# First full kernel: layernorm, a top-k-masked gated projection and a routed mixture of experts, written with explicit engine programs and semaphores

A Trainium2 kernel in raw Bass, reviewed for correctness before it was run.

## The reference

~~~python
import numpy as np
import jax
import jax.numpy as jnp
def _softmax(x, axis=-1):
    return jax.nn.softmax(x, axis=axis)
def _gelu(x):
    return jax.nn.gelu(x, approximate=True)
def _silu(x):
    return jax.nn.silu(x)
def _sigmoid(x):
    return jax.nn.sigmoid(x)
def _layernorm(x, axis=-1, eps=1e-05):
    m = jnp.mean(x, axis=axis, keepdims=True)
    v = jnp.var(x, axis=axis, keepdims=True)
    return (x - m) / jnp.sqrt(v + eps)
def _scatter_add(tgt, idx, src, axis=0):
    return tgt.at[idx].add(src)
def _segment_sum(src, seg, n):
    return jax.ops.segment_sum(src, seg, n)
kernel_name = 'mk_recurrent_d1_jaxref_r8_0770d9'
def setup_inputs(seed: int=0):
    np.random.seed(seed)
    _w = jnp.asarray
    def _L0_attn_setup():
        import jax, jax.numpy as jnp
        import numpy as np
        K_FACTOR = 0.5
        key = jax.random.key(seed)
        k1, k2, k3, k4 = jax.random.split(key, 4)
        B, S, H, I = (1, 256, 512, 1376)
        x = jax.random.normal(k1, (B, S, H), dtype=jnp.float32)
        w_gate = jax.random.normal(k2, (I, H), dtype=jnp.float32) * 0.02
        w_up = jax.random.normal(k3, (I, H), dtype=jnp.float32) * 0.02
        w_down = jax.random.normal(k4, (H, I), dtype=jnp.float32) * 0.02
        return {'x': x, 'w_gate': w_gate, 'w_up': w_up, 'w_down': w_down}
    _L0_attn_in = _L0_attn_setup()
    def _L0_ffn_setup():
        import jax, jax.numpy as jnp
        import numpy as np
        DIM = 512
        INTER = 128
        E = 16
        GROUPS = 4
        LIM = 2
        K = 2
        SHARED_INTER = 2 * INTER
        SCALE = 1.0
        key = jax.random.key(seed)
        ks = jax.random.split(key, 16)
        def n(k, shape, s=0.02):
            return jax.random.normal(k, shape, jnp.float32) * s
        return {'x': jax.random.normal(ks[0], (1, 256, DIM), jnp.float32), 'router_w': n(ks[1], (DIM, E)), 'router_b': n(ks[2], (E,)), 'router_bias': n(ks[3], (E,), 1.0), 'ew1': n(ks[4], (E, DIM, INTER)), 'eb1': n(ks[5], (E, INTER)), 'ew2': n(ks[6], (E, DIM, INTER)), 'eb2': n(ks[7], (E, INTER)), 'ew3': n(ks[8], (E, INTER, DIM)), 'eb3': n(ks[9], (E, DIM)), 'sw1': n(ks[10], (DIM, SHARED_INTER)), 'sb1': n(ks[11], (SHARED_INTER,)), 'sw2': n(ks[12], (DIM, SHARED_INTER)), 'sb2': n(ks[13], (SHARED_INTER,)), 'sw3': n(ks[14], (SHARED_INTER, DIM)), 'sb3': n(ks[15], (DIM,))}
    _L0_ffn_in = _L0_ffn_setup()
    _d = {'L0_attn_x': _L0_attn_in['x'], 'L0_attn_w_gate': _L0_attn_in['w_gate'], 'L0_attn_w_up': _L0_attn_in['w_up'], 'L0_attn_w_down': _L0_attn_in['w_down'], 'L0_ffn_router_w': _L0_ffn_in['router_w'], 'L0_ffn_router_b': _L0_ffn_in['router_b'], 'L0_ffn_router_bias': _L0_ffn_in['router_bias'], 'L0_ffn_ew1': _L0_ffn_in['ew1'], 'L0_ffn_eb1': _L0_ffn_in['eb1'], 'L0_ffn_ew2': _L0_ffn_in['ew2'], 'L0_ffn_eb2': _L0_ffn_in['eb2'], 'L0_ffn_ew3': _L0_ffn_in['ew3'], 'L0_ffn_eb3': _L0_ffn_in['eb3'], 'L0_ffn_sw1': _L0_ffn_in['sw1'], 'L0_ffn_sb1': _L0_ffn_in['sb1'], 'L0_ffn_sw2': _L0_ffn_in['sw2'], 'L0_ffn_sb2': _L0_ffn_in['sb2'], 'L0_ffn_sw3': _L0_ffn_in['sw3'], 'L0_ffn_sb3': _L0_ffn_in['sb3']}
    _x0 = _d['L0_attn_x']
    _d['L0_attn_x'] = jax.random.normal(jax.random.fold_in(jax.random.key(seed), 1), (4, 256, 512), dtype=_x0.dtype)
    del _x0
    return _d
def reference(L0_attn_x, L0_attn_w_gate, L0_attn_w_up, L0_attn_w_down, L0_ffn_router_w, L0_ffn_router_b, L0_ffn_router_bias, L0_ffn_ew1, L0_ffn_eb1, L0_ffn_ew2, L0_ffn_eb2, L0_ffn_ew3, L0_ffn_eb3, L0_ffn_sw1, L0_ffn_sb1, L0_ffn_sw2, L0_ffn_sb2, L0_ffn_sw3, L0_ffn_sb3):
    def _L0_attn_ref(x, w_gate, w_up, w_down):
        import jax, jax.numpy as jnp
        import numpy as np
        K_FACTOR = 0.5
        s = jax.nn.silu(jnp.einsum('bsh,ih->bsi', x, w_gate))
        B, S, I = s.shape
        k = int(K_FACTOR * I)
        _, idx = jax.lax.top_k(-jnp.abs(s), k)
        flat = s.reshape(B * S, I)
        rows = jnp.arange(B * S)[:, None]
        flat = flat.at[rows, idx.reshape(B * S, k)].set(0.0)
        s = flat.reshape(B, S, I)
        s = s * jnp.einsum('bsh,ih->bsi', x, w_up)
        return jnp.einsum('bsi,hi->bsh', s, w_down)
    def _L0_ffn_ref(x, router_w, router_b, router_bias, ew1, eb1, ew2, eb2, ew3, eb3, sw1, sb1, sw2, sb2, sw3, sb3):
        import jax, jax.numpy as jnp
        import numpy as np
        DIM = 512
        INTER = 128
        E = 16
        GROUPS = 4
        LIM = 2
        K = 2
        SHARED_INTER = 2 * INTER
        SCALE = 1.0
        shape = x.shape
        xt = x.reshape(-1, DIM)
        T = xt.shape[0]
        logits = xt @ router_w + router_b
        scores = jax.nn.softmax(logits.astype(jnp.float32), axis=-1) + router_bias
        g = scores.reshape(T, GROUPS, E // GROUPS)
        _, gidx = jax.lax.top_k(g.max(axis=-1), LIM)
        keep = jnp.zeros((T, GROUPS), bool).at[jnp.arange(T)[:, None], gidx].set(True)
        masked = jnp.where(keep[:, :, None], g, -jnp.inf).reshape(T, E)
        _, idx = jax.lax.top_k(masked, K)
        vals = (jnp.take_along_axis(scores, idx, axis=1) * SCALE).astype(x.dtype)
        gate = jnp.zeros((T, E), x.dtype).at[jnp.arange(T)[:, None], idx].add(vals)
        def step(y, p):
            w1, b1, w2, b2, w3, b3, ge = p
            h = jax.nn.silu(xt @ w1 + b1) * (xt @ w2 + b2)
            return (y + ge[:, None] * (h @ w3 + b3), None)
        y, _ = jax.lax.scan(step, jnp.zeros_like(xt), (ew1, eb1, ew2, eb2, ew3, eb3, gate.T))
        z = jax.nn.silu(xt @ sw1 + sb1) * (xt @ sw2 + sb2) @ sw3 + sb3
        return (y + z).reshape(shape)
    x = L0_attn_x
    xn = _layernorm(x, axis=-1)
    s = _L0_attn_ref(xn, L0_attn_w_gate, L0_attn_w_up, L0_attn_w_down)
    g = _silu(_L0_ffn_ref(xn, L0_ffn_router_w, L0_ffn_router_b, L0_ffn_router_bias, L0_ffn_ew1, L0_ffn_eb1, L0_ffn_ew2, L0_ffn_eb2, L0_ffn_ew3, L0_ffn_eb3, L0_ffn_sw1, L0_ffn_sb1, L0_ffn_sw2, L0_ffn_sb2, L0_ffn_sw3, L0_ffn_sb3))
    x = x + s * g
    return x
_drawn_inputs = setup_inputs
def setup_inputs(seed=0):
    import zlib
    import numpy as np
    out = dict(_drawn_inputs(seed))
    spreads = {}
    factors = {}
    for name, (base, spread) in spreads.items():
        noise = np.random.default_rng([zlib.crc32(name.encode()), seed]).standard_normal(out[name].shape)
        drawn = base * np.exp(spread * noise) if base else spread * noise
        out[name] = jnp.asarray(drawn.astype(out[name].dtype))
    for name, factor in factors.items():
        out[name] = (out[name] * factor).astype(out[name].dtype)
    return out
~~~

## The kernel

A first version; none has passed the check yet.

The kernel normalises 1024 tokens, computes the gate projection, and finds each token's 688th smallest |silu| by a 31-step bit search on VectorE. Those search steps run inside the expert loop. Tokens are sorted into 31 expert slot tiles through a scattered index list, so each tile needs only one expert's weights. Buffers are double-buffered and heavily aliased to fit SBUF, and hand-counted semaphores order all engines and DMA queues.

~~~python
from contextlib import ExitStack
import concourse.bass as bass
from concourse import mybir
F32 = mybir.dt.float32
BF16 = mybir.dt.bfloat16
I32 = mybir.dt.int32
ALU = mybir.AluOpType
ACT = mybir.ActivationFunctionType
AX_X = mybir.AxisListType.X
P = 128
EPS = 1e-5
GROUPS, GROUP_LIMIT, TOP_K = 4, 2, 2
KEEP_FACTOR = 0.5
BIG = 3e38
BANK = 512
def gated_block_kernel(nc, x, w_gate_t, w_up_t, w_down_t, router_w, router_b, router_bias, expert_w,
                       expert_b3, shared_w12, shared_b12, shared_w3, shared_b3, out):
    T, H = x.shape
    I = w_gate_t.shape[1]
    E = router_w.shape[1]
    M = P
    SM = shared_w3.shape[0]
    NT = T // P
    HC = H // P
    IC = -(-I // P)
    I_LAST = I - (IC - 1) * P
    SC = SM // P
    N_DROP = int(KEEP_FACTOR * I)
    PER_GROUP = E // GROUPS
    SLOT_TILES = T * TOP_K // P + E - 1
    SLOTS = SLOT_TILES * P
    EW = expert_w.shape[1]
    W3_AT = 2 * HC * M
    B_AT = W3_AT + H
    PIECES = [(a, min(a + BANK, I)) for a in range(0, I, BANK)]
    NP_ = len(PIECES)
    BITS = 31
    CHUNKS = [(k * P, min((k + 1) * P, I)) for k in range(IC)]
    assert H == BANK and SLOT_TILES == BITS and SLOT_TILES % 2 == 1 and expert_w.shape[0] == E * P
    with ExitStack() as ctx:
        def sb(name, shape, dt=F32):
            return ctx.enter_context(nc.sbuf_tensor(name, shape, dt))
        def sem(name):
            return ctx.enter_context(nc.semaphore(name))
        bank = [ctx.enter_context(nc.psum_tensor(f"bank{i}", [P, BANK], F32)) for i in range(8)]
        xn_rows = nc.dram_tensor("xn_rows", [T, H], F32).ap()
        slot_token_dram = nc.dram_tensor("slot_token_dram", [SLOTS, 1], I32).ap()
        slot_y = nc.dram_tensor("slot_y", [SLOTS, H], F32).ap()
        wgd = sb("wgd", [P, max(HC * I, IC * H)])
        wg = wgd[:, 0:HC * I].rearrange("p (k n) -> p k n", k=HC)
        wd = wgd[:, 0:IC * H].rearrange("p (k n) -> p k n", k=IC)
        wu = sb("wu", [P, HC, I])
        sw12 = sb("sw12", [P, 2 * HC, SM])
        sw3 = sb("sw3", [P, SC, H])
        sb12 = sb("sb12", [P, 2 * SC])
        rw = sb("rw", [P, HC, E])
        b3_all = sb("b3_all", [E + 1, H])
        rb_all = sb("rb_all", [P, 2, E])
        ew = sb("ew", [P, 2, EW])
        x_in = sb("x_in", [P, 2, H])
        xn = sb("xn", [P, 2, H])
        xnT = sb("xnT", [P, HC, T])
        s = sb("s", [P, NT, I])
        mag = sb("mag", [P, NT, I])
        shT = sb("shT", [P, SC, T])
        gateT = sb("gateT", [E + 1, T])
        ident = sb("ident", [P, P])
        before = sb("before", [P, P])
        ones = sb("ones", [P, P])
        zero1 = sb("zero1", [P, 1])
        stats = sb("stats", [P, 2, 6])
        mv = sb("mv", [P, 2, 2])
        ln = sb("ln", [P, 2, 4])
        sc_t = sb("sc_t", [P, NT, E])
        spare = mag[:, NT - 1, :]
        table = lambda n: spare[:, n * NT * E:(n + 1) * NT * E].rearrange("p (t e) -> p t e", t=NT)
        ex_t = table(0)
        tmp_t = sb("tmp_t", [P, NT, E])
        msk_t = table(1)
        pick = [sb(f"pick{k}", [P, NT, E]) for k in range(TOP_K)]
        hits = sb("hits", [P, NT, E])
        pos_t = table(2)
        tot_t = table(3)
        run_t = sb("run_t", [P, E])
        tiles_i = sb("tiles_i", [P, E], I32)
        tiles_f = sb("tiles_f", [P, E])
        tiles_end = sb("tiles_end", [P, E])
        first_tile = sb("first_tile", [P, E])
        gm = sb("gm", [P, NT, GROUPS])
        gtmp = sb("gtmp", [P, NT, GROUPS])
        gpick = [sb(f"gpick{k}", [P, NT, GROUPS]) for k in range(GROUP_LIMIT)]
        red = sb("red", [P, NT])
        red2 = sb("red2", [P, NT])
        val = [sb(f"val{k}", [P, NT]) for k in range(TOP_K)]
        gates = sb("gates", [P, NT, E + 1])
        rank_e = sb("rank_e", [P, E])
        iota_j = sb("iota_j", [P, SLOT_TILES])
        iota_i = sb("iota_i", [P, SLOT_TILES], I32)
        te_cmp = spare[:, 4 * NT * E:4 * NT * E + SLOT_TILES * E].rearrange("p (j e) -> p j e", e=E)
        te_f = sb("te_f", [P, SLOT_TILES])
        tile_expert = sb("tile_expert", [P, SLOT_TILES], I32)
        slot_f = sb("slot_f", [P, NT])
        slot_of = [sb(f"slot_of{k}", [P, NT], I32) for k in range(TOP_K)]
        slot_blk = sb("slot_blk", [P, NT], I32)
        slot_bf = sb("slot_bf", [P, NT])
        list_at = [sb(f"list_at{k}", [P, NT], I32) for k in range(TOP_K)]
        token_no = sb("token_no", [P, NT], I32)
        zero_list = sb("zero_list", [P, SLOT_TILES], I32)
        slot_token = sb("slot_token", [P, SLOT_TILES], I32)
        token_col = sb("token_col", [P, 2], I32)
        cnt = sb("cnt", [P, NT])
        thr = sb("thr", [P, NT], I32)
        cand = sb("cand", [P, NT], I32)
        add = sb("add", [P, NT], I32)
        bit_f = sb("bit_f", [P, 1])
        bit_i = sb("bit_i", [P, 1], I32)
        need = sb("need", [P, NT])
        junk = sb("junk", [P, I], BF16)
        xg = sw12[:, 0:HC, :].rearrange("p k n -> p (k n)").rearrange("p (b h) -> p b h", b=2)
        xgT = sw12[:, HC:2 * HC, :].rearrange("p k n -> p (k n)").rearrange("p (b h) -> p b h", b=2)
        sil = sb("sil", [P, 2, P])
        hT = sb("hT", [P, 2, P])
        y_sb = sb("y_sb", [P, 2, H])
        ssil = y_sb
        tie = ew[:, 0, 0:I]
        sdT = ew[:, 1, 0:IC * P]
        yk = [xg, xgT]
        mix, g = xn[:, 0, :], xn[:, 1, :]
        o_sb = y_sb
        names = """const_ready x_loaded router_loaded gate_w_loaded shared_loaded up_w_loaded down_w_loaded
            ln_stat ln_root xn_ready xn_stored xnT_psum xnT_ready logits_ready exp_in exp_out picks_ready
            rank_ready gates_ready gateT_psum gateT_ready lists_ready list_zeroed list_scattered list_loaded
            gate_psum s_ready mag_ready shared_psum ssil_ready shT_ready
            ew_loaded0 ew_loaded1 xg_loaded0 xg_loaded1 token_copied xgT_psum xgT_ready h_psum sil_ready hT_ready
            y_psum y_ready y_stored0 y_stored1 masked_ready
            up_psum su_ready sdT_psum sdT_ready down_psum z_psum yk_loaded0 yk_loaded1
            x_again mix_ready g_ready o_ready out_stored dve_step""".split()
        S = {n: sem(n) for n in names}
        ew_loaded = [S["ew_loaded0"], S["ew_loaded1"]]
        xg_loaded = [S["xg_loaded0"], S["xg_loaded1"]]
        y_stored = [S["y_stored0"], S["y_stored1"]]
        yk_loaded = [S["yk_loaded0"], S["yk_loaded1"]]
        block = ctx.enter_context(nc.Block())
        @block.sync
        def _(sp):
            for t in range(NT):
                if t >= 2:
                    sp.wait_ge(S["xn_ready"], t - 1)
                sp.dma_start(x_in[:, t % 2, :], x[t * P:(t + 1) * P, :]).then_inc(S["x_loaded"], 16)
                if t == 1:
                    sp.dma_start(rw[:], router_w.rearrange("(k p) e -> p k e", p=P)).then_inc(S["router_loaded"], 16)
                    sp.dma_start(rb_all[:, 0, :], router_b.broadcast_to([P, E])).then_inc(S["router_loaded"], 16)
                    sp.dma_start(rb_all[:, 1, :], router_bias.broadcast_to([P, E])).then_inc(S["router_loaded"], 16)
                    sp.dma_start(wg, w_gate_t.rearrange("(k p) n -> p k n", p=P)).then_inc(S["gate_w_loaded"], 16)
                if t >= 1:
                    sp.wait_ge(S["xn_ready"], t)
                    sp.dma_start(xn_rows[(t - 1) * P:t * P, :], xn[:, (t - 1) % 2, :]).then_inc(S["xn_stored"], 16)
            sp.wait_ge(S["xn_ready"], NT)
            sp.dma_start(xn_rows[(NT - 1) * P:NT * P, :], xn[:, (NT - 1) % 2, :]).then_inc(S["xn_stored"], 16)
            sp.dma_start(sw12[:], shared_w12.rearrange("(k p) n -> p k n", p=P)).then_inc(S["shared_loaded"], 16)
            sp.dma_start(sw3[:], shared_w3.rearrange("(k p) n -> p k n", p=P)).then_inc(S["shared_loaded"], 16)
            sp.dma_start(sb12[:], shared_b12).then_inc(S["shared_loaded"], 16)
            sp.dma_start(b3_all[0:E, :], expert_b3).then_inc(S["shared_loaded"], 16)
            sp.dma_start(b3_all[E:E + 1, :], shared_b3).then_inc(S["shared_loaded"], 16)
            sp.dma_start(wu[:], w_up_t.rearrange("(k p) n -> p k n", p=P)).then_inc(S["up_w_loaded"], 16)
            def load_expert(j, buf):
                e = sp.value_load(tile_expert[0:1, bass.ds(j, 1)], min_val=0, max_val=E - 1)
                sp.dma_start(ew[:, buf, :], expert_w[bass.ds(e * P, P), :]).then_inc(ew_loaded[buf], 16)
            def store_y(j, buf):
                sp.wait_ge(S["y_ready"], j + 1)
                sp.dma_start(slot_y[bass.ds(j * P, P), :], y_sb[:, buf, :]).then_inc(y_stored[buf], 16)
            sp.wait_ge(S["lists_ready"], 1)
            load_expert(0, 0)
            load_expert(1, 1)
            with sp.Fori(0, (SLOT_TILES - 3) // 2) as i:
                for b in range(2):
                    store_y(i * 2 + b, b)
                    load_expert(i * 2 + b + 2, b)
            store_y(SLOT_TILES - 3, 0)
            load_expert(SLOT_TILES - 1, 0)
            store_y(SLOT_TILES - 2, 1)
            store_y(SLOT_TILES - 1, 0)
            sp.wait_ge(S["gate_psum"], NT * NP_)
            sp.dma_start(wd[:, 0:IC - 1, :], w_down_t[0:(IC - 1) * P, :].rearrange("(k p) n -> p k n", p=P)
                         ).then_inc(S["down_w_loaded"], 16)
            sp.dma_start(wd[0:I_LAST, IC - 1, :], w_down_t[(IC - 1) * P:I, :]).then_inc(S["down_w_loaded"], 16)
            for t in range(NT):
                if t >= 2:
                    sp.wait_ge(S["o_ready"], t - 1)
                sp.dma_start(x_in[:, t % 2, :], x[t * P:(t + 1) * P, :]).then_inc(S["x_again"], 16)
                if t >= 1:
                    sp.wait_ge(S["o_ready"], t)
                    sp.dma_start(out[(t - 1) * P:t * P, :], o_sb[:, (t - 1) % 2, :]).then_inc(S["out_stored"], 16)
            sp.wait_ge(S["o_ready"], NT)
            sp.dma_start(out[(NT - 1) * P:NT * P, :], o_sb[:, (NT - 1) % 2, :]).then_inc(S["out_stored"], 16)
            sp.wait_ge(S["out_stored"], 16 * NT)
            sp.wait_ge(y_stored[0], 16 * ((SLOT_TILES + 1) // 2))
            sp.wait_ge(y_stored[1], 16 * (SLOT_TILES // 2))
        @block.gpsimd
        def _(pool):
            pool.memset(ident[:], 0.0).then_inc(S["const_ready"], 1)
            pool.memset(ones[:], 1.0).then_inc(S["const_ready"], 1)
            pool.memset(zero1[:], 0.0).then_inc(S["const_ready"], 1)
            pool.memset(zero_list[:], 0).then_inc(S["const_ready"], 1)
            pool.iota(token_no[:], [[P, NT]], base=0, channel_multiplier=1).then_inc(S["const_ready"], 1)
            pool.iota(iota_i[:], [[1, SLOT_TILES]], base=0, channel_multiplier=0).then_inc(S["const_ready"], 1)
            pool.memset(gates[:, :, E:E + 1], 1.0).then_inc(S["const_ready"], 1)
            pool.wait_ge(S["const_ready"], 7)
            pool.affine_select(out=ident[:], in_=ident[:], compare_op=ALU.not_equal, fill=1.0, base=0,
                               pattern=[[-1, P]], channel_multiplier=1).then_inc(S["const_ready"], 1)
            pool.affine_select(out=before[:], in_=ones[:], compare_op=ALU.is_gt, fill=0.0, base=0,
                               pattern=[[1, P]], channel_multiplier=-1).then_inc(S["const_ready"], 1)
            list_view = slot_token_dram.rearrange("(p j) a -> p (j a)", p=P)
            pool.dma_start(list_view, zero_list[:]).then_inc(S["list_zeroed"], 16)
            pool.wait_ge(S["list_zeroed"], 16)
            pool.wait_ge(S["lists_ready"], 1)
            for t in range(NT):
                for k in range(TOP_K):
                    pool.indirect_dma_start(
                        out=slot_token_dram, out_offset=bass.IndirectOffsetOnAxis(ap=list_at[k][:, t:t + 1], axis=0),
                        in_=token_no[:, t:t + 1], in_offset=None).then_inc(S["list_scattered"], 16)
            pool.wait_ge(S["list_scattered"], 16 * NT * TOP_K)
            pool.dma_start(slot_token[:], list_view).then_inc(S["list_loaded"], 16)
            pool.wait_ge(S["list_loaded"], 16)
            pool.wait_ge(S["xn_stored"], 16 * NT)
            def gather_tokens(j, buf):
                pool.tensor_copy(token_col[:, buf:buf + 1], slot_token[:, bass.ds(j, 1)]).then_inc(S["token_copied"], 1)
                pool.wait_ge(S["token_copied"], j + 1)
                pool.indirect_dma_start(
                    out=xg[:, buf, :], out_offset=None, in_=xn_rows,
                    in_offset=bass.IndirectOffsetOnAxis(ap=token_col[:, buf:buf + 1], axis=0)
                ).then_inc(xg_loaded[buf], 16)
            pool.wait_ge(S["shared_psum"], 4 * SC)
            gather_tokens(0, 0)
            gather_tokens(1, 1)
            with pool.Fori(0, (SLOT_TILES - 3) // 2) as i:
                for b in range(2):
                    pool.wait_ge(S["xgT_psum"], i * 2 + b + 1)
                    gather_tokens(i * 2 + b + 2, b)
            pool.wait_ge(S["xgT_psum"], SLOT_TILES - 2)
            gather_tokens(SLOT_TILES - 1, 0)
            pool.wait_ge(y_stored[0], 16 * ((SLOT_TILES + 1) // 2))
            pool.wait_ge(y_stored[1], 16 * (SLOT_TILES // 2))
            for t in range(NT):
                if t >= 2:
                    pool.wait_ge(S["mix_ready"], t - 1)
                for k in range(TOP_K):
                    pool.indirect_dma_start(
                        out=yk[k][:, t % 2, :], out_offset=None, in_=slot_y,
                        in_offset=bass.IndirectOffsetOnAxis(ap=slot_of[k][:, t:t + 1], axis=0)
                    ).then_inc(yk_loaded[t % 2], 16)
        @block.scalar
        def _(act):
            for t in range(NT + 1):
                if t < NT:
                    act.wait_ge(S["ln_stat"], t + 1)
                    nc.scalar.activation(ln[:, t % 2, 1:2], ln[:, t % 2, 0:1], ACT.Sqrt).then_inc(S["ln_root"], 1)
                if t >= 1:
                    act.wait_ge(S["xnT_psum"], t)
                    nc.scalar.activation(xnT[:, :, (t - 1) * P:t * P],
                                         bank[6 + (t - 1) % 2][:].rearrange("p (k m) -> p k m", k=HC),
                                         ACT.Copy).then_inc(S["xnT_ready"], 1)
            act.wait_ge(S["exp_in"], 1)
            nc.scalar.activation(ex_t, tmp_t[:], ACT.Exp).then_inc(S["exp_out"], 1)
            for t in range(NT):
                for c, (a, b) in enumerate(PIECES):
                    act.wait_ge(S["gate_psum"], t * NP_ + c + 1)
                    nc.scalar.activation(s[:, t, a:b], bank[c][:, 0:b - a], ACT.Silu).then_inc(S["s_ready"], 1)
            act.wait_ge(S["shared_loaded"], 16 * 5)
            for u in range(2 * SC):
                c = u // 2
                act.wait_ge(S["shared_psum"], 2 * u + 1)
                if u >= 2:
                    act.wait_ge(S["shT_ready"], u - 1)
                nc.scalar.activation(ssil[:, u % 2, :], bank[(3, 6)[u % 2]][:], ACT.Silu,
                                     bias=sb12[:, c:c + 1]).then_inc(S["ssil_ready"], 1)
            def copy_xgT(j, buf):
                act.wait_ge(S["xgT_psum"], j + 1)
                nc.scalar.activation(xgT[:, buf, :], bank[buf][:], ACT.Copy).then_inc(S["xgT_ready"], 1)
            def silu_h(j, buf):
                act.wait_ge(S["h_psum"], j + 1)
                nc.scalar.activation(sil[:, buf, :], bank[2 + buf][:, 0:P], ACT.Silu,
                                     bias=ew[:, buf, B_AT:B_AT + 1]).then_inc(S["sil_ready"], 1)
            copy_xgT(0, 0)
            with act.Fori(0, (SLOT_TILES - 1) // 2) as i:
                for b in range(2):
                    copy_xgT(i * 2 + b + 1, 1 - b)
                    silu_h(i * 2 + b, b)
            silu_h(SLOT_TILES - 1, 0)
            act.wait_ge(S["gate_psum"], NT * NP_)
            for t in range(NT):
                for q in range(3):
                    n = min(4, IC - 4 * q)
                    act.wait_ge(S["sdT_psum"], 3 * t + q + 1)
                    nc.scalar.activation(sdT[:, 4 * q * P:(4 * q + n) * P], bank[3 + q][:, 0:n * P],
                                         ACT.Copy).then_inc(S["sdT_ready"], 1)
                act.wait_ge(S["mix_ready"], t + 1)
                nc.scalar.activation(g, mix, ACT.Silu).then_inc(S["g_ready"], 1)
        @block.vector
        def _(dve):
            V = nc.vector
            steps = [0]
            def step(ins):
                steps[0] += 1
                ins.then_inc(S["dve_step"], 1)
                dve.wait_ge(S["dve_step"], steps[0])
            dve.wait_ge(S["const_ready"], 9)
            for t in range(NT):
                b = t % 2
                dve.wait_ge(S["x_loaded"], 16 * (t + 1))
                step(V.bn_stats(stats[:, b, :], x_in[:, b, :]))
                step(V.bn_aggr(mv[:, b, :], stats[:, b, :]))
                V.tensor_scalar(ln[:, b, 0:1], mv[:, b, 1:2], EPS, None, ALU.add).then_inc(S["ln_stat"], 1)
                dve.wait_ge(S["ln_root"], t + 1)
                step(V.reciprocal(ln[:, b, 1:2], ln[:, b, 1:2]))
                step(V.tensor_tensor(ln[:, b, 2:3], ln[:, b, 1:2], ln[:, b, 1:2], ALU.mult))
                step(V.tensor_tensor(ln[:, b, 2:3], ln[:, b, 2:3], ln[:, b, 0:1], ALU.mult))
                step(V.tensor_scalar(ln[:, b, 2:3], ln[:, b, 2:3], -0.5, 1.5, ALU.mult, ALU.add))
                step(V.tensor_tensor(ln[:, b, 3:4], ln[:, b, 1:2], ln[:, b, 2:3], ALU.mult))
                if t >= 2:
                    dve.wait_ge(S["xn_stored"], 16 * (t - 1))
                    dve.wait_ge(S["xnT_psum"], t - 1)
                V.tensor_scalar(xn[:, b, :], x_in[:, b, :], mv[:, b, 0:1], ln[:, b, 3:4], ALU.subtract,
                                ALU.mult).then_inc(S["xn_ready"], 1)
            dve.wait_ge(S["router_loaded"], 16 * 3)
            dve.wait_ge(S["logits_ready"], 1)
            lg = bank[5][:, 0:NT * E].rearrange("p (t e) -> p t e", t=NT)
            over_t = lambda v: v[:, None, :].to_broadcast([P, NT, E])
            over_e = lambda v, n=E: v[:, :, None].to_broadcast([P, NT, n])
            step(V.tensor_tensor(sc_t[:], lg, over_t(rb_all[:, 0, :]), ALU.add))
            step(V.tensor_reduce(red[:], sc_t[:], AX_X, ALU.max))
            V.tensor_tensor(tmp_t[:], sc_t[:], over_e(red[:]), ALU.subtract).then_inc(S["exp_in"], 1)
            step(V.tensor_scalar(rank_e[:], iota_i[:, 0:E], -1.0, float(E), ALU.mult, ALU.add))
            step(V.tensor_copy(iota_j[:], iota_i[:]))
            dve.wait_ge(S["exp_out"], 1)
            step(V.tensor_reduce(red[:], ex_t, AX_X, ALU.add))
            step(V.reciprocal(red[:], red[:]))
            step(V.tensor_tensor(sc_t[:], ex_t, over_e(red[:]), ALU.mult))
            step(V.tensor_tensor(sc_t[:], sc_t[:], over_t(rb_all[:, 1, :]), ALU.add))
            def first_max(onehot, table, tmp, n):
                weight = rank_e[:, E - n:E]
                w = weight[:, None, :].to_broadcast([P, NT, n])
                step(V.tensor_reduce(red[:], table, AX_X, ALU.max))
                step(V.tensor_tensor(tmp, table, over_e(red[:], n), ALU.is_equal))
                step(V.tensor_tensor(tmp, tmp, w, ALU.mult))
                step(V.tensor_reduce(red2[:], tmp, AX_X, ALU.max))
                step(V.tensor_tensor(onehot, w, over_e(red2[:], n), ALU.is_equal))
            step(V.tensor_reduce(gm[:], sc_t[:].rearrange("p t (g e) -> p t g e", g=GROUPS), AX_X, ALU.max))
            first_max(gpick[0][:], gm[:], gtmp[:], GROUPS)
            step(V.scalar_tensor_tensor(gm[:], gpick[0][:], -BIG, gm[:], ALU.mult, ALU.add))
            first_max(gpick[1][:], gm[:], gtmp[:], GROUPS)
            step(V.tensor_tensor(gtmp[:], gpick[0][:], gpick[1][:], ALU.add))
            step(V.tensor_scalar(gtmp[:], gtmp[:], BIG, -BIG, ALU.mult, ALU.add))
            step(V.tensor_tensor(msk_t.rearrange("p t (g e) -> p t g e", g=GROUPS),
                                 sc_t[:].rearrange("p t (g e) -> p t g e", g=GROUPS),
                                 gtmp[:, :, :, None].to_broadcast([P, NT, GROUPS, PER_GROUP]), ALU.add))
            first_max(pick[0][:], msk_t, tmp_t[:], E)
            step(V.scalar_tensor_tensor(msk_t, pick[0][:], -BIG, msk_t, ALU.mult, ALU.add))
            first_max(pick[1][:], msk_t, tmp_t[:], E)
            V.tensor_tensor(hits[:], pick[0][:], pick[1][:], ALU.add).then_inc(S["picks_ready"], 1)
            for k in range(TOP_K):
                step(V.tensor_tensor(tmp_t[:], pick[k][:], sc_t[:], ALU.mult))
                step(V.tensor_reduce(val[k][:], tmp_t[:], AX_X, ALU.add))
            step(V.tensor_tensor(tmp_t[:], pick[0][:], over_e(val[0][:]), ALU.mult))
            step(V.tensor_tensor(msk_t, pick[1][:], over_e(val[1][:]), ALU.mult))
            V.tensor_tensor(gates[:, :, 0:E], tmp_t[:], msk_t, ALU.add).then_inc(S["gates_ready"], 1)
            dve.wait_ge(S["rank_ready"], 1)
            rank_ps = bank[5][:, P:2 * P].rearrange("p (t e) -> p t e", t=NT)
            total_ps = bank[5][:, 2 * P:3 * P].rearrange("p (t e) -> p t e", t=NT)
            step(V.tensor_copy(tot_t, total_ps))
            step(V.memset(run_t[:], 0.0))
            for t in range(NT):
                step(V.tensor_tensor(pos_t[:, t, :], run_t[:], rank_ps[:, t, :], ALU.add))
                step(V.tensor_tensor(run_t[:], run_t[:], tot_t[:, t, :], ALU.add))
            step(V.tensor_scalar(tiles_i[:], run_t[:], float(P - 1), None, ALU.add))
            step(V.tensor_scalar(tiles_i[:], tiles_i[:], P.bit_length() - 1, None, ALU.arith_shift_right))
            step(V.tensor_copy(tiles_f[:], tiles_i[:]))
            step(V.tensor_tensor_scan(tiles_end[:], zero1[:].to_broadcast([P, E]), tiles_f[:], 0.0, ALU.add, ALU.add))
            step(V.tensor_tensor(first_tile[:], tiles_end[:], tiles_f[:], ALU.subtract))
            step(V.tensor_scalar(run_t[:], first_tile[:], float(P), None, ALU.mult))
            step(V.tensor_tensor(pos_t, pos_t, over_t(run_t[:]), ALU.add))
            for k in range(TOP_K):
                step(V.tensor_tensor(tmp_t[:], pick[k][:], pos_t, ALU.mult))
                step(V.tensor_reduce(slot_f[:], tmp_t[:], AX_X, ALU.add))
                step(V.tensor_copy(slot_of[k][:], slot_f[:]))
                step(V.tensor_scalar(slot_blk[:], slot_of[k][:], P.bit_length() - 1, None, ALU.arith_shift_right))
                step(V.tensor_copy(slot_bf[:], slot_blk[:]))
                step(V.tensor_scalar(slot_f[:], slot_f[:], float(SLOT_TILES), None, ALU.mult))
                step(V.scalar_tensor_tensor(list_at[k][:], slot_bf[:], float(1 - P * SLOT_TILES), slot_f[:],
                                            ALU.mult, ALU.add))
            step(V.tensor_tensor(te_cmp, first_tile[:, None, :].to_broadcast([P, SLOT_TILES, E]),
                                 iota_j[:, :, None].to_broadcast([P, SLOT_TILES, E]), ALU.is_le))
            step(V.tensor_reduce(te_f[:], te_cmp, AX_X, ALU.add))
            V.tensor_scalar(tile_expert[:], te_f[:], -1.0, None, ALU.add).then_inc(S["lists_ready"], 1)
            dve.wait_ge(S["gateT_psum"], 1)
            for q in range(2):
                ins = V.tensor_copy(gateT[:, q * BANK:(q + 1) * BANK], bank[6 + q][0:E + 1, :])
            ins.then_inc(S["gateT_ready"], 1)
            for t in range(NT):
                dve.wait_ge(S["s_ready"], NP_ * (t + 1))
                ins = V.tensor_scalar(mag[:, t, :].bitcast(I32), s[:, t, :].bitcast(I32), 0x7FFFFFFF, None, ALU.bitwise_and)
            step(ins)
            step(V.memset(bit_f[:], float(2 ** (BITS - 1))))
            step(V.memset(thr[:], 0))
            dve.wait_ge(S["shared_loaded"], 16 * 5)
            for u in range(2 * SC):
                c, half = u // 2, u % 2
                dve.wait_ge(S["ssil_ready"], u + 1)
                dve.wait_ge(S["shared_psum"], 2 * u + 2)
                V.scalar_tensor_tensor(shT[:, c, half * BANK:(half + 1) * BANK], bank[(4, 7)[u % 2]][:],
                                       sb12[:, SC + c:SC + c + 1], ssil[:, u % 2, :],
                                       ALU.add, ALU.mult).then_inc(S["shT_ready"], 1)
            def link(ins, at):
                ins.then_inc(S["dve_step"], 1)
                dve.wait_ge(S["dve_step"], at)
            base = steps[0]
            def select_bit(j):
                at = base + j * 6
                link(V.tensor_copy(bit_i[:], bit_f[:]), at + 1)
                link(V.tensor_tensor(cand[:], thr[:], bit_i[:].to_broadcast([P, NT]), ALU.bitwise_or), at + 2)
                for t in range(NT):
                    ins = V.tensor_scalar(junk[:], mag[:, t, :], cand[:, t:t + 1].bitcast(F32), None, ALU.is_lt, ALU.add,
                                          accum_out=cnt[:, t:t + 1])
                link(ins, at + 3)
                link(V.tensor_scalar(add[:], cnt[:], float(N_DROP), bit_f[:], ALU.is_lt, ALU.mult), at + 4)
                link(V.tensor_tensor(thr[:], thr[:], add[:], ALU.bitwise_or), at + 5)
                link(V.tensor_scalar(bit_f[:], bit_f[:], 0.5, None, ALU.mult), at + 6)
            def mul_h(j, buf):
                dve.wait_ge(S["sil_ready"], j + 1)
                V.scalar_tensor_tensor(hT[:, buf, :], bank[2 + buf][:, P:2 * P], ew[:, buf, B_AT + 1:B_AT + 2],
                                       sil[:, buf, :], ALU.add, ALU.mult).then_inc(S["hT_ready"], 1)
            def copy_y(j, buf, first=False):
                dve.wait_ge(S["y_psum"], j + 1)
                if not first:
                    dve.wait_ge(y_stored[buf], stored_before(j, buf))
                V.tensor_copy(y_sb[:, buf, :], bank[4 + buf][:]).then_inc(S["y_ready"], 1)
            def stored_before(j, buf):
                return (j - buf) * 8
            mul_h(0, 0)
            select_bit(0)
            mul_h(1, 1)
            copy_y(0, 0, first=True)
            select_bit(1)
            mul_h(2, 0)
            copy_y(1, 1, first=True)
            select_bit(2)
            with dve.Fori(0, (SLOT_TILES - 3) // 2) as i:
                for b in range(2):
                    j = i * 2 + b + 3
                    mul_h(j, 1 - b)
                    copy_y(j - 1, b)
                    select_bit(j)
            copy_y(SLOT_TILES - 1, 0)
            steps[0] = base + BITS * 6
            thr_f = thr[:].bitcast(F32)
            for t in range(NT):
                ins = V.tensor_scalar(junk[:], mag[:, t, :], thr_f[:, t:t + 1], None, ALU.is_lt, ALU.add,
                                      accum_out=cnt[:, t:t + 1])
            step(ins)
            step(V.tensor_scalar(need[:], cnt[:], -1.0, float(N_DROP), ALU.mult, ALU.add))
            for t in range(NT):
                th = thr_f[:, t:t + 1]
                step(V.tensor_scalar(junk[:], mag[:, t, :], th, None, ALU.is_equal))
                step(V.tensor_tensor_scan(tie, zero1[:].to_broadcast([P, I]), junk[:], 0.0, ALU.add, ALU.add))
                step(V.scalar_tensor_tensor(tie, tie, need[:, t:t + 1], junk[:], ALU.is_gt, ALU.mult))
                step(V.scalar_tensor_tensor(mag[:, t, :], mag[:, t, :], th, tie, ALU.is_gt, ALU.add))
                step(V.tensor_tensor(s[:, t, :], s[:, t, :], mag[:, t, :], ALU.mult))
            def finish(t):
                b = t % 2
                dve.wait_ge(yk_loaded[b], 16 * TOP_K * (t // 2 + 1))
                dve.wait_ge(S["z_psum"], t + 1)
                step(V.scalar_tensor_tensor(mix, yk[0][:, b, :], val[0][:, t:t + 1], bank[7][:], ALU.mult, ALU.add))
                V.scalar_tensor_tensor(mix, yk[1][:, b, :], val[1][:, t:t + 1], mix, ALU.mult,
                                       ALU.add).then_inc(S["mix_ready"], 1)
                dve.wait_ge(S["g_ready"], t + 1)
                dve.wait_ge(S["down_psum"], t + 1)
                if t >= 2:
                    dve.wait_ge(S["out_stored"], 16 * (t - 1))
                step(V.tensor_tensor(o_sb[:, b, :], g, bank[6][:], ALU.mult))
                dve.wait_ge(S["x_again"], 16 * (t + 1))
                V.tensor_tensor(o_sb[:, b, :], o_sb[:, b, :], x_in[:, b, :], ALU.add).then_inc(S["o_ready"], 1)
            for t in range(NT):
                for c, (a, b) in enumerate(PIECES):
                    dve.wait_ge(S["up_psum"], t * NP_ + c + 1)
                    V.tensor_tensor(s[:, t, a:b], s[:, t, a:b], bank[c][:, 0:b - a], ALU.mult).then_inc(S["su_ready"], 1)
                if t >= 1:
                    finish(t - 1)
            finish(NT - 1)
        @block.tensor
        def _(pe):
            TE = nc.tensor
            pe.wait_ge(S["const_ready"], 9)
            for t in range(NT):
                pe.wait_ge(S["xn_ready"], t + 1)
                if t >= 2:
                    pe.wait_ge(S["xnT_ready"], t - 1)
                for k in range(HC):
                    ins = TE.transpose(bank[6 + t % 2][:, k * P:(k + 1) * P], xn[:, t % 2, k * P:(k + 1) * P], ident[:])
                ins.then_inc(S["xnT_psum"], 1)
            pe.wait_ge(S["xnT_ready"], NT)
            pe.wait_ge(S["router_loaded"], 16 * 3)
            for t in range(NT):
                for k in range(HC):
                    ins = TE.matmul(bank[5][:, t * E:(t + 1) * E], xnT[:, k, t * P:(t + 1) * P], rw[:, k, :],
                                    start=(k == 0), stop=(k == HC - 1))
            ins.then_inc(S["logits_ready"], 1)
            def project(t, w, done, emptied):
                for c, (a, b) in enumerate(PIECES):
                    if emptied is not None:
                        pe.wait_ge(*emptied(c))
                    for k in range(HC):
                        ins = TE.matmul(bank[c][:, 0:b - a], xnT[:, k, t * P:(t + 1) * P], w[:, k, a:b],
                                        start=(k == 0), stop=(k == HC - 1))
                    ins.then_inc(done, 1)
            pe.wait_ge(S["gate_w_loaded"], 16)
            for t in range(NT):
                project(t, wg, S["gate_psum"],
                        (lambda c, t=t: (S["s_ready"], (t - 1) * NP_ + c + 1)) if t else None)
                if t == NT - 2:
                    pe.wait_ge(S["picks_ready"], 1)
                    flat = hits[:].rearrange("p t e -> p (t e)")
                    TE.matmul(bank[5][:, P:2 * P], before[:], flat, start=True, stop=True)
                    TE.matmul(bank[5][:, 2 * P:3 * P], ones[:], flat, start=True, stop=True).then_inc(S["rank_ready"], 1)
                    pe.wait_ge(S["gates_ready"], 1)
                    for q in range(NT):
                        ins = TE.transpose(bank[6 + q // 4][0:E + 1, (q % 4) * P:(q % 4 + 1) * P], gates[:, q, :], ident[:])
                    ins.then_inc(S["gateT_psum"], 1)
            pe.wait_ge(S["shared_loaded"], 16 * 5)
            pe.wait_ge(S["gateT_ready"], 1)
            for u in range(2 * SC):
                c, half = u // 2, u % 2
                for m in range(2):
                    if u >= 2:
                        pe.wait_ge(S["shT_ready"], u - 1)
                    dst = bank[((3, 4), (6, 7))[u % 2][m]]
                    for k in range(HC):
                        ins = TE.matmul(dst[:], sw12[:, m * HC + k, c * P:(c + 1) * P],
                                        xnT[:, k, half * BANK:(half + 1) * BANK], start=(k == 0), stop=(k == HC - 1))
                    ins.then_inc(S["shared_psum"], 1)
            def transpose_xg(buf, loaded):
                pe.wait_ge(xg_loaded[buf], loaded)
                for k in range(HC):
                    ins = TE.transpose(bank[buf][:, k * P:(k + 1) * P], xg[:, buf, k * P:(k + 1) * P], ident[:])
                ins.then_inc(S["xgT_psum"], 1)
            def project_h(j, buf, loaded, first=False):
                pe.wait_ge(S["xgT_ready"], j + 1)
                pe.wait_ge(ew_loaded[buf], loaded)
                for m in range(2):
                    for k in range(HC):
                        ins = TE.matmul(bank[2 + buf][:, m * P:(m + 1) * P], ew[:, buf, (m * HC + k) * M:(m * HC + k + 1) * M],
                                        xgT[:, buf, k * P:(k + 1) * P], start=(k == 0), stop=(k == HC - 1))
                ins.then_inc(S["h_psum"], 1)
            def project_y(j, buf, first=False):
                pe.wait_ge(S["hT_ready"], j + 1)
                if not first:
                    pe.wait_ge(S["y_ready"], j - 1)
                TE.matmul(bank[4 + buf][:], hT[:, buf, :], ew[:, buf, W3_AT:W3_AT + H], start=True,
                          stop=True).then_inc(S["y_psum"], 1)
            pe.wait_ge(S["s_ready"], NT * NP_)
            pe.wait_ge(S["shT_ready"], 2 * SC)
            transpose_xg(0, 16)
            project_h(0, 0, 16)
            transpose_xg(1, 16)
            project_h(1, 1, 16)
            project_y(0, 0, first=True)
            transpose_xg(0, 32)
            project_h(2, 0, 32)
            project_y(1, 1, first=True)
            transpose_xg(1, 32)
            with pe.Fori(0, (SLOT_TILES - 5) // 2) as i:
                for b in range(2):
                    j = i * 2 + b + 3
                    buf = 1 - b
                    project_h(j, buf, i * 16 + 32 + 16 * b)
                    project_y(j - 1, b)
                    transpose_xg(b, i * 16 + 48)
            j = SLOT_TILES - 2
            n = (SLOT_TILES + 1) // 2
            project_h(j, 1, 16 * (n - 1))
            project_y(j - 1, 0)
            transpose_xg(0, 16 * n)
            project_h(j + 1, 0, 16 * n)
            project_y(j, 1)
            project_y(j + 1, 0)
            pe.wait_ge(S["up_w_loaded"], 16)
            pe.wait_ge(S["y_ready"], SLOT_TILES)
            pe.wait_ge(S["down_w_loaded"], 32)
            def up(t):
                project(t, wu, S["up_psum"],
                        (lambda c, t=t: (S["su_ready"], (t - 1) * NP_ + c + 1)) if t else None)
            up(0)
            for t in range(NT):
                if t + 1 < NT:
                    up(t + 1)
                if t >= 1:
                    pe.wait_ge(S["mix_ready"], t)
                for k in range(SC):
                    TE.matmul(bank[7][:], shT[:, k, t * P:(t + 1) * P], sw3[:, k, :], start=(k == 0), stop=False)
                TE.matmul(bank[7][:], gateT[:, t * P:(t + 1) * P], b3_all[:], start=False, stop=True).then_inc(S["z_psum"], 1)
                pe.wait_ge(S["su_ready"], NP_ * (t + 1))
                for q in range(3):
                    if t >= 1:
                        pe.wait_ge(S["sdT_ready"], 3 * (t - 1) + q + 1)
                    for k in range(4 * q, min(4 * q + 4, IC)):
                        a, b = CHUNKS[k]
                        ins = TE.transpose(bank[3 + q][0:b - a, (k % 4) * P:(k % 4 + 1) * P], s[:, t, a:b], ident[:])
                    ins.then_inc(S["sdT_psum"], 1)
                if t >= 1:
                    pe.wait_ge(S["o_ready"], t)
                for k in range(IC):
                    a, b = CHUNKS[k]
                    if k % 4 == 0:
                        pe.wait_ge(S["sdT_ready"], 3 * t + k // 4 + 1)
                    ins = TE.matmul(bank[6][:], sdT[0:b - a, k * P:(k + 1) * P], wd[0:b - a, k, :],
                                    start=(k == 0), stop=(k == IC - 1))
                ins.then_inc(S["down_psum"], 1)
def kernel(L0_attn_x, L0_attn_w_gate, L0_attn_w_up, L0_attn_w_down, L0_ffn_router_w, L0_ffn_router_b,
           L0_ffn_router_bias, L0_ffn_ew1, L0_ffn_eb1, L0_ffn_ew2, L0_ffn_eb2, L0_ffn_ew3, L0_ffn_eb3,
           L0_ffn_sw1, L0_ffn_sb1, L0_ffn_sw2, L0_ffn_sb2, L0_ffn_sw3, L0_ffn_sb3):
    import numpy as np
    import concourse.bacc as bacc
    from concourse.bass_utils import run_bass_kernel_spmd
    x = np.asarray(L0_attn_x)
    B, S_, H = x.shape
    ew1, ew2, ew3 = (np.asarray(w) for w in (L0_ffn_ew1, L0_ffn_ew2, L0_ffn_ew3))
    E, _, M = ew1.shape
    def by_partition(w):
        return w.reshape(E, H // P, P, M).transpose(0, 2, 1, 3).reshape(E * P, H // P * M)
    eb = [np.asarray(b).reshape(E * M, 1) for b in (L0_ffn_eb1, L0_ffn_eb2)]
    expert_w = np.concatenate([by_partition(ew1), by_partition(ew2), ew3.reshape(E * M, H), *eb], axis=1)
    sb1, sb2 = (np.asarray(b).reshape(-1, P).T for b in (L0_ffn_sb1, L0_ffn_sb2))
    arrays = {
        "x": x.reshape(B * S_, H),
        "w_gate_t": np.asarray(L0_attn_w_gate).T,
        "w_up_t": np.asarray(L0_attn_w_up).T,
        "w_down_t": np.asarray(L0_attn_w_down).T,
        "router_w": np.asarray(L0_ffn_router_w),
        "router_b": np.asarray(L0_ffn_router_b).reshape(1, E),
        "router_bias": np.asarray(L0_ffn_router_bias).reshape(1, E),
        "expert_w": expert_w,
        "expert_b3": np.asarray(L0_ffn_eb3),
        "shared_w12": np.concatenate([np.asarray(L0_ffn_sw1), np.asarray(L0_ffn_sw2)], axis=0),
        "shared_b12": np.concatenate([sb1, sb2], axis=1),
        "shared_w3": np.asarray(L0_ffn_sw3),
        "shared_b3": np.asarray(L0_ffn_sb3).reshape(1, H),
    }
    arrays = {n: np.ascontiguousarray(a) for n, a in arrays.items()}
    nc = bacc.Bacc("TRN2", target_bir_lowering=False, num_devices=1)
    args = [nc.dram_tensor(n, a.shape, mybir.dt.from_np(a.dtype), kind="ExternalInput").ap() for n, a in arrays.items()]
    out = nc.dram_tensor("out", (B * S_, H), F32, kind="ExternalOutput").ap()
    gated_block_kernel(nc, *args, out)
    r = run_bass_kernel_spmd(nc, [arrays], core_ids=[0])
    return r.results[0]["out"].reshape(B, S_, H)
~~~

## The check

The check is the build for the chip, then a run in the instruction-level simulator with its race detector on. The run must end, and the outputs must be finite and agree with the reference within bounds. The ways it can end:

A. it passes
B. a data race: two accesses to the same memory (SBUF, PSUM or DRAM) that nothing orders, a PSUM bank conflict among them
C. a semaphore race: a wait that different increments can meet, or an increment or clear that is not ordered with a wait and can change what the wait sees
D. deadlock or hang: instructions wait on each other for ever, whether the build finds the cycle, the simulator stops, or the run times out
E. NaN or inf turns up in an output or on the way
F. wrong values: finite, but they differ from the reference by more than the check allows
G. a read of memory that was never written or still holds another tile's data, or an access out of bounds
H. the build refuses the kernel: no space, an operand or instruction that the hardware rules do not allow, or a check of the builder such as low-precision accumulation
I. the chip stops the program with an error

## The review, before the run

**DMA completion semaphores (least trusted).** In the expert loop each in-flight buffer has its own semaphore: `ew_loaded0/1`, `xg_loaded0/1`, `y_stored0/1`. The last phase does the same with `yk_loaded0/1`. Four other streams use one semaphore for two buffers and wait on intermediate counts.

- `x_loaded`: sync issues the loads for t=0 and t=1 with no wait between them. VectorE then does `dve.wait_ge(S["x_loaded"], 16 * (t + 1))`, which is 16 at t=0. Increments from either load can meet that wait. Load 2 needs only `xn_ready >= 1`, so it can overlap load 1 in the same way.
- `xn_stored`: at tile t VectorE waits for `16 * (t - 1)`. Store t-1 needs only `xn_ready >= t`, already true, so it can be in flight beside store t-2, the one the wait is meant to cover.
- `x_again` and `out_stored` repeat both shapes in the last phase.

The Trainium skill's DMA page says completion is not FIFO per issuing engine, and that two in-flight DMAs sharing a semaphore can fill each other's count. Nothing in the code orders these pairs. It is harmless only if the detector treats DMAs of one queue as completing in order.

Other shared DMA semaphores are safe because the wait is for the full total: `router_loaded` 48, `shared_loaded` 80, `down_w_loaded` 32, `list_scattered` 256. `yk_loaded` waits for both gathers, and the next pair on it needs `mix_ready`.

**Expert loop counts.**
- Pool gathers 0, 1, then 2..29 over 14 trips, then 30.
- PE peels tiles 0..2 and runs j=3..28 over 13 trips, with `i * 16 + 32 + 16 * b` giving 32, 48, 48, 64. The tail waits are 240 and 256, matching 15 and 16 loads.
- ACT runs 15 trips plus a tail. VectorE covers search bits 0..30. Sync stores 0..30.
- `at = base + j * 6` matches the six linked steps.

**Buffer reuse in the loop.** `xgT`, `sil`, `hT` and banks 0–5 are each protected by PE order plus `xgT_ready`, `hT_ready` or `y_ready`. Expert weights reload only after `y_ready >= j+1`. No cycle of waits was found.

**Aliases.**
- `xg`/`xgT` over `sw12`: `shared_psum >= 8` is all eight groups.
- `wd` over `wg`: `gate_psum >= 24`.
- `tie` and `sdT` over `ew`: used only after the last `y_psum`.
- `yk`, `mix` and `o_sb` follow the full `y_stored` and `xn_stored` waits.
- The `spare` tables use 1008 of 1376 columns and are finished before `mag` tile 7 is written.

**PSUM.** Each bank change follows a wait. ACT and VectorE read bank 2/3 in turn through `sil_ready`. Rows 96–127 of the last transposed chunk hold old finite data, and `sdT[0:b-a]` leaves them out.

**Final phase.** `up(t+1)` runs before z(t), while VectorE does su(t+1) before finish(t). Tracing t=0, 1 and 7 finds no cycle.

**Same-engine hazards.** Dependent VectorE reads are stepped. `junk` is rewritten eight times in program order with no reader between, and no wait orders the rewrites among themselves.

**Indices and numerics.**
- The tile bound is floor((2048 + 16·127)/128) = 31.
- The list address `31*slot + j*(1 - 3968)` equals p·31 + j.
- Ties take the lowest index, as top_k does. ±3e38 never overflows.
- The bit search returns the 688th smallest value exactly, and `need` drops the earliest ties.

**Space.** The tensors sum to about 212,350 bytes per partition, about 212,550 with 32-byte padding. Roughly 212,992 is usable, so it fits with very little margin. Builder checks, such as the BF16 `junk` beside an FP32 `accum_out`, are a smaller risk.

The loop arithmetic holds. The unsplit double-buffered DMA semaphores are the open defect, and the first is reached at the first tile.

Chances: A 0.27, B 0.10, C 0.44, D 0.02, E 0.01, F 0.05, G 0.02, H 0.08, I 0.01.

Forecast: C.

## The result

The version failed with a semaphore race.

~~~text
SemaphoreRace: DVE (I-624) waits for semaphore $101 x_loaded >= 16, which can be met by SP (I-52) (incremented it to 16) and also by SP (I-53) (incremented it to 32): on hardware the wait may pass after either.
~~~

## The repair

A later version passed the same check. Against the failing version:

~~~diff
--- before.py
+++ after.py
@@ -107,7 +107,6 @@
         token_no = sb("token_no", [P, NT], I32)
         zero_list = sb("zero_list", [P, SLOT_TILES], I32)
         slot_token = sb("slot_token", [P, SLOT_TILES], I32)
-        token_col = sb("token_col", [P, 2], I32)
         cnt = sb("cnt", [P, NT])
         thr = sb("thr", [P, NT], I32)
         cand = sb("cand", [P, NT], I32)
@@ -127,26 +126,30 @@
         yk = [xg, xgT]
         mix, g = xn[:, 0, :], xn[:, 1, :]
         o_sb = y_sb
-        names = """const_ready x_loaded router_loaded gate_w_loaded shared_loaded up_w_loaded down_w_loaded
-            ln_stat ln_root xn_ready xn_stored xnT_psum xnT_ready logits_ready exp_in exp_out picks_ready
+        names = """const_ready x_loaded0 x_loaded1 router_loaded gate_w_loaded shared_loaded up_w_loaded down_w_loaded
+            ln_stat ln_root xn_ready xn_stored0 xn_stored1 xnT_psum xnT_ready logits_ready exp_in exp_out picks_ready
             rank_ready gates_ready gateT_psum gateT_ready lists_ready list_zeroed list_scattered list_loaded
             gate_psum s_ready mag_ready shared_psum ssil_ready shT_ready
-            ew_loaded0 ew_loaded1 xg_loaded0 xg_loaded1 token_copied xgT_psum xgT_ready h_psum sil_ready hT_ready
+            ew_loaded0 ew_loaded1 xg_loaded0 xg_loaded1 xgT_psum xgT_ready h_psum sil_ready hT_ready
             y_psum y_ready y_stored0 y_stored1 masked_ready
             up_psum su_ready sdT_psum sdT_ready down_psum z_psum yk_loaded0 yk_loaded1
-            x_again mix_ready g_ready o_ready out_stored dve_step""".split()
+            x_again0 x_again1 mix_ready g_ready o_ready out_stored0 out_stored1 dve_step""".split()
         S = {n: sem(n) for n in names}
         ew_loaded = [S["ew_loaded0"], S["ew_loaded1"]]
         xg_loaded = [S["xg_loaded0"], S["xg_loaded1"]]
         y_stored = [S["y_stored0"], S["y_stored1"]]
         yk_loaded = [S["yk_loaded0"], S["yk_loaded1"]]
+        x_loaded = [S["x_loaded0"], S["x_loaded1"]]
+        x_again = [S["x_again0"], S["x_again1"]]
+        xn_stored = [S["xn_stored0"], S["xn_stored1"]]
+        out_stored = [S["out_stored0"], S["out_stored1"]]
         block = ctx.enter_context(nc.Block())
         @block.sync
         def _(sp):
             for t in range(NT):
                 if t >= 2:
                     sp.wait_ge(S["xn_ready"], t - 1)
-                sp.dma_start(x_in[:, t % 2, :], x[t * P:(t + 1) * P, :]).then_inc(S["x_loaded"], 16)
+                sp.dma_start(x_in[:, t % 2, :], x[t * P:(t + 1) * P, :]).then_inc(x_loaded[t % 2], 16)
                 if t == 1:
                     sp.dma_start(rw[:], router_w.rearrange("(k p) e -> p k e", p=P)).then_inc(S["router_loaded"], 16)
                     sp.dma_start(rb_all[:, 0, :], router_b.broadcast_to([P, E])).then_inc(S["router_loaded"], 16)
@@ -154,9 +157,9 @@
                     sp.dma_start(wg, w_gate_t.rearrange("(k p) n -> p k n", p=P)).then_inc(S["gate_w_loaded"], 16)
                 if t >= 1:
                     sp.wait_ge(S["xn_ready"], t)
-                    sp.dma_start(xn_rows[(t - 1) * P:t * P, :], xn[:, (t - 1) % 2, :]).then_inc(S["xn_stored"], 16)
+                    sp.dma_start(xn_rows[(t - 1) * P:t * P, :], xn[:, (t - 1) % 2, :]).then_inc(xn_stored[(t - 1) % 2], 16)
             sp.wait_ge(S["xn_ready"], NT)
-            sp.dma_start(xn_rows[(NT - 1) * P:NT * P, :], xn[:, (NT - 1) % 2, :]).then_inc(S["xn_stored"], 16)
+            sp.dma_start(xn_rows[(NT - 1) * P:NT * P, :], xn[:, (NT - 1) % 2, :]).then_inc(xn_stored[(NT - 1) % 2], 16)
             sp.dma_start(sw12[:], shared_w12.rearrange("(k p) n -> p k n", p=P)).then_inc(S["shared_loaded"], 16)
             sp.dma_start(sw3[:], shared_w3.rearrange("(k p) n -> p k n", p=P)).then_inc(S["shared_loaded"], 16)
             sp.dma_start(sb12[:], shared_b12).then_inc(S["shared_loaded"], 16)
@@ -187,13 +190,14 @@
             for t in range(NT):
                 if t >= 2:
                     sp.wait_ge(S["o_ready"], t - 1)
-                sp.dma_start(x_in[:, t % 2, :], x[t * P:(t + 1) * P, :]).then_inc(S["x_again"], 16)
+                sp.dma_start(x_in[:, t % 2, :], x[t * P:(t + 1) * P, :]).then_inc(x_again[t % 2], 16)
                 if t >= 1:
                     sp.wait_ge(S["o_ready"], t)
-                    sp.dma_start(out[(t - 1) * P:t * P, :], o_sb[:, (t - 1) % 2, :]).then_inc(S["out_stored"], 16)
+                    sp.dma_start(out[(t - 1) * P:t * P, :], o_sb[:, (t - 1) % 2, :]).then_inc(out_stored[(t - 1) % 2], 16)
             sp.wait_ge(S["o_ready"], NT)
-            sp.dma_start(out[(NT - 1) * P:NT * P, :], o_sb[:, (NT - 1) % 2, :]).then_inc(S["out_stored"], 16)
-            sp.wait_ge(S["out_stored"], 16 * NT)
+            sp.dma_start(out[(NT - 1) * P:NT * P, :], o_sb[:, (NT - 1) % 2, :]).then_inc(out_stored[(NT - 1) % 2], 16)
+            for b in range(2):
+                sp.wait_ge(out_stored[b], 16 * (NT // 2))
             sp.wait_ge(y_stored[0], 16 * ((SLOT_TILES + 1) // 2))
             sp.wait_ge(y_stored[1], 16 * (SLOT_TILES // 2))
         @block.gpsimd
@@ -222,23 +226,16 @@
             pool.wait_ge(S["list_scattered"], 16 * NT * TOP_K)
             pool.dma_start(slot_token[:], list_view).then_inc(S["list_loaded"], 16)
             pool.wait_ge(S["list_loaded"], 16)
-            pool.wait_ge(S["xn_stored"], 16 * NT)
-            def gather_tokens(j, buf):
-                pool.tensor_copy(token_col[:, buf:buf + 1], slot_token[:, bass.ds(j, 1)]).then_inc(S["token_copied"], 1)
-                pool.wait_ge(S["token_copied"], j + 1)
+            for b in range(2):
+                pool.wait_ge(xn_stored[b], 16 * (NT // 2))
+            pool.wait_ge(S["shared_psum"], 4 * SC)
+            for j in range(SLOT_TILES):
+                if j >= 2:
+                    pool.wait_ge(S["xgT_psum"], j - 1)
                 pool.indirect_dma_start(
-                    out=xg[:, buf, :], out_offset=None, in_=xn_rows,
-                    in_offset=bass.IndirectOffsetOnAxis(ap=token_col[:, buf:buf + 1], axis=0)
-                ).then_inc(xg_loaded[buf], 16)
-            pool.wait_ge(S["shared_psum"], 4 * SC)
-            gather_tokens(0, 0)
-            gather_tokens(1, 1)
-            with pool.Fori(0, (SLOT_TILES - 3) // 2) as i:
-                for b in range(2):
-                    pool.wait_ge(S["xgT_psum"], i * 2 + b + 1)
-                    gather_tokens(i * 2 + b + 2, b)
-            pool.wait_ge(S["xgT_psum"], SLOT_TILES - 2)
-            gather_tokens(SLOT_TILES - 1, 0)
+                    out=xg[:, j % 2, :], out_offset=None, in_=xn_rows,
+                    in_offset=bass.IndirectOffsetOnAxis(ap=slot_token[:, j:j + 1], axis=0)
+                ).then_inc(xg_loaded[j % 2], 16)
             pool.wait_ge(y_stored[0], 16 * ((SLOT_TILES + 1) // 2))
             pool.wait_ge(y_stored[1], 16 * (SLOT_TILES // 2))
             for t in range(NT):
@@ -307,7 +304,7 @@
             dve.wait_ge(S["const_ready"], 9)
             for t in range(NT):
                 b = t % 2
-                dve.wait_ge(S["x_loaded"], 16 * (t + 1))
+                dve.wait_ge(x_loaded[b], 16 * (t // 2 + 1))
                 step(V.bn_stats(stats[:, b, :], x_in[:, b, :]))
                 step(V.bn_aggr(mv[:, b, :], stats[:, b, :]))
                 V.tensor_scalar(ln[:, b, 0:1], mv[:, b, 1:2], EPS, None, ALU.add).then_inc(S["ln_stat"], 1)
@@ -318,7 +315,7 @@
                 step(V.tensor_scalar(ln[:, b, 2:3], ln[:, b, 2:3], -0.5, 1.5, ALU.mult, ALU.add))
                 step(V.tensor_tensor(ln[:, b, 3:4], ln[:, b, 1:2], ln[:, b, 2:3], ALU.mult))
                 if t >= 2:
-                    dve.wait_ge(S["xn_stored"], 16 * (t - 1))
+                    dve.wait_ge(xn_stored[b], 16 * (t // 2))
                     dve.wait_ge(S["xnT_psum"], t - 1)
                 V.tensor_scalar(xn[:, b, :], x_in[:, b, :], mv[:, b, 0:1], ln[:, b, 3:4], ALU.subtract,
                                 ALU.mult).then_inc(S["xn_ready"], 1)
@@ -414,17 +411,17 @@
                 ins.then_inc(S["dve_step"], 1)
                 dve.wait_ge(S["dve_step"], at)
             base = steps[0]
+            PER_BIT = NT + 5
             def select_bit(j):
-                at = base + j * 6
+                at = base + j * PER_BIT
                 link(V.tensor_copy(bit_i[:], bit_f[:]), at + 1)
                 link(V.tensor_tensor(cand[:], thr[:], bit_i[:].to_broadcast([P, NT]), ALU.bitwise_or), at + 2)
                 for t in range(NT):
-                    ins = V.tensor_scalar(junk[:], mag[:, t, :], cand[:, t:t + 1].bitcast(F32), None, ALU.is_lt, ALU.add,
-                                          accum_out=cnt[:, t:t + 1])
-                link(ins, at + 3)
-                link(V.tensor_scalar(add[:], cnt[:], float(N_DROP), bit_f[:], ALU.is_lt, ALU.mult), at + 4)
-                link(V.tensor_tensor(thr[:], thr[:], add[:], ALU.bitwise_or), at + 5)
-                link(V.tensor_scalar(bit_f[:], bit_f[:], 0.5, None, ALU.mult), at + 6)
+                    link(V.tensor_scalar(junk[:], mag[:, t, :], cand[:, t:t + 1].bitcast(F32), None, ALU.is_lt, ALU.add,
+                                         accum_out=cnt[:, t:t + 1]), at + 3 + t)
+                link(V.tensor_scalar(add[:], cnt[:], float(N_DROP), bit_f[:], ALU.is_lt, ALU.mult), at + NT + 3)
+                link(V.tensor_tensor(thr[:], thr[:], add[:], ALU.bitwise_or), at + NT + 4)
+                link(V.tensor_scalar(bit_f[:], bit_f[:], 0.5, None, ALU.mult), at + NT + 5)
             def mul_h(j, buf):
                 dve.wait_ge(S["sil_ready"], j + 1)
                 V.scalar_tensor_tensor(hT[:, buf, :], bank[2 + buf][:, P:2 * P], ew[:, buf, B_AT + 1:B_AT + 2],
@@ -451,12 +448,11 @@
                     copy_y(j - 1, b)
                     select_bit(j)
             copy_y(SLOT_TILES - 1, 0)
-            steps[0] = base + BITS * 6
+            steps[0] = base + BITS * PER_BIT
             thr_f = thr[:].bitcast(F32)
             for t in range(NT):
-                ins = V.tensor_scalar(junk[:], mag[:, t, :], thr_f[:, t:t + 1], None, ALU.is_lt, ALU.add,
-                                      accum_out=cnt[:, t:t + 1])
-            step(ins)
+                step(V.tensor_scalar(junk[:], mag[:, t, :], thr_f[:, t:t + 1], None, ALU.is_lt, ALU.add,
+                                     accum_out=cnt[:, t:t + 1]))
             step(V.tensor_scalar(need[:], cnt[:], -1.0, float(N_DROP), ALU.mult, ALU.add))
             for t in range(NT):
                 th = thr_f[:, t:t + 1]
@@ -475,9 +471,9 @@
                 dve.wait_ge(S["g_ready"], t + 1)
                 dve.wait_ge(S["down_psum"], t + 1)
                 if t >= 2:
-                    dve.wait_ge(S["out_stored"], 16 * (t - 1))
+                    dve.wait_ge(out_stored[b], 16 * (t // 2))
                 step(V.tensor_tensor(o_sb[:, b, :], g, bank[6][:], ALU.mult))
-                dve.wait_ge(S["x_again"], 16 * (t + 1))
+                dve.wait_ge(x_again[b], 16 * (t // 2 + 1))
                 V.tensor_tensor(o_sb[:, b, :], o_sb[:, b, :], x_in[:, b, :], ALU.add).then_inc(S["o_ready"], 1)
             for t in range(NT):
                 for c, (a, b) in enumerate(PIECES):
~~~

## Why

**The fault.** One semaphore counted DMA loads into two buffers, and both loads could be in flight when the first wait was made. On the sync engine the load is

`sp.dma_start(x_in[:, t % 2, :], x[t * P:(t + 1) * P, :]).then_inc(S["x_loaded"], 16)`

and the only wait in front of it in the loop body sits under `if t >= 2:`. The loads for t=0 and t=1 are therefore issued back to back.

VectorE waits with `dve.wait_ge(S["x_loaded"], 16 * (t + 1))`. Only t=0 gives the value 16, so the message names VectorE's wait for the first tile. The two increments it names, to 16 and to 32, are the first two on that semaphore, which are the loads for t=0 and t=1.

Nothing orders the two completions. Load 1 can supply part of the 16 while load 0 is unfinished, and `V.bn_stats` would then read `x_in[:, 0, :]` too early. That is the tool's "the wait may pass after either".

**The same shape elsewhere.** The code has three more streams of this kind. The run stopped at `x_loaded`, so it shows none of them failing.
- `xn_stored`: at t=2 VectorE waits for 16, meaning store 0. Store 1 needs only `xn_ready` >= 2, already reached, so it may be in flight as well.
- `out_stored`: in `finish(2)` the wait for 16 can be met by store 0 or store 1 in the same way.
- `x_again`: its first two loads are issued with no wait between them, like those of `x_loaded`.

**What removes it.** The repair gives each buffer its own semaphore, `x_loaded[t % 2]`, and waits for `16 * (t // 2 + 1)`. On `x_loaded[0]` the increments come from loads 0, 2, 4 and 6.

Load 2 is issued only after `xn_ready` reaches 1. VectorE signals that at the end of tile 0, after its wait for 16 has passed. Until that wait has passed, load 0 is the only DMA that can increment the semaphore. The argument repeats for every t, so this is a cure and not a silencing.

The other three streams get the same split. For `xn_stored[0]`, the wait at t=2 is for 16, and store 2 needs `xn_ready` >= 3, which comes after that wait. The waits for everything become `16 * (NT // 2)`, or 64, on each half.

**What has nothing to do with it.**
- Pool's gather loop is unrolled and reads `slot_token[:, j:j + 1]` directly, so `token_col` and `token_copied` go. The wait on `xgT_psum` keeps its value: `i * 2 + b + 1` is `j - 1`.
- Each counting `V.tensor_scalar` into `junk` now has its own increment and wait, so a search step takes `NT + 5` = 13 increments instead of 6.

**What is not settled.** No run shows whether the check would have objected to the gather loop or to the `junk` rewrites once the semaphores were split. An increment on the last instruction of a group is not refused in itself. The `mag` loop keeps that form in the passing version, though it writes a different slice on each pass. A version with only the semaphore split is not run.

## On a chip

It can do harm on a chip. By the Trainium skill's DMA page, a DMA's 16 is the sum of up to 16 engines finishing independently, and two DMAs in flight on one semaphore were seen on trn2 to let a wait pass with partitions still stale. Here the first tile's statistics could be taken from partly unloaded `x_in`; this kernel itself was not run on a chip.

## The review in hindsight

The forecast was right and named the very wait in the message. The deciding step was "sync issues the loads for t=0 and t=1 with no wait between them", set beside the wait for 16 at t=0 and the conclusion "Increments from either load can meet that wait." It also listed `xn_stored`, `x_again` and `out_stored`, and the repair splits exactly those four.

Separating intermediate counts from full totals kept the list short. The repair leaves `router_loaded`, `shared_loaded`, `down_w_loaded` and `list_scattered` alone, and the passing version still relies on them.

One hedge weakened it: "It is harmless only if the detector treats DMAs of one queue as completing in order." The message's "on hardware the wait may pass after either" settles that for two DMAs issued from the same engine, so the 0.27 left on A was too high.

The review passed `junk` as "rewritten eight times in program order with no reader between". The repair adds a wait after each rewrite, but no run shows that the old form was wrong.

## What to carry to other kernels

Where a double buffer is filled or drained by DMA, list for each wait every DMA on that semaphore that may be issued before the wait has passed. If more than one can still be in flight and the wait is below their full total, the count does not say which one landed. Use one semaphore per buffer, and check that the next DMA on it is issued only after something that follows the wait. Issuing both DMAs from the same engine does not order their completions.
